# A change to a kernel

A Trainium2 kernel in Tile for eight cores. Each change is traced through the code before it is run; then its result is given, and at the end why.

## The inputs

From the reference program:

~~~python
kernel_name = 'mk_flamingo_gated_d1_seqx_r4_0f1a32'
~~~

The reference program's inputs, by name, type and shape, before any split over the cores:

~~~text
x: bfloat16 [2, 1024, 256]
ctx_1024: bfloat16 [2, 77, 256]
g_xattn: bfloat16 [1]
g_ffn: bfloat16 [1]
L0_xattn_Wq: bfloat16 [256, 256]
L0_xattn_bq: bfloat16 [256]
L0_xattn_Wk: bfloat16 [256, 256]
L0_xattn_bk: bfloat16 [256]
L0_xattn_Wv: bfloat16 [256, 256]
L0_xattn_bv: bfloat16 [256]
L0_xattn_Wo: bfloat16 [256, 256]
L0_xattn_bo: bfloat16 [256]
L0_ffn_w_gate: bfloat16 [704, 256]
L0_ffn_w_up: bfloat16 [704, 256]
L0_ffn_w_down: bfloat16 [256, 704]
~~~

## The kernel

This version passes the check below.

~~~python
import concourse.bass as bass
import concourse.tile as tile
from concourse import mybir
F32 = mybir.dt.float32
BF = mybir.dt.bfloat16
F16 = mybir.dt.float16
U16 = mybir.dt.uint16
A = mybir.AluOpType
AF = mybir.ActivationFunctionType
AX = mybir.AxisListType
GROUPS = [list(range(8))]
RND = 1.5 * 2.0**32
QS = 2.0**14
def input_shard_spec():
    return {
        "x": ("core_a", ("core_b", "hbm"), None),
        "ctx_1024": ("core_a", None, None),
        "L0_ffn_w_gate": (("core_a", "core_b", "hbm"), None),
        "L0_ffn_w_up": (("core_a", "core_b", "hbm"), None),
        "L0_ffn_w_down": (("core_a", "core_b", "hbm"), None),
    }
def kernel(tc, ins, outs):
    nc = tc.nc
    v, s, g, t, sy = nc.vector, nc.scalar, nc.gpsimd, nc.tensor, nc.sync
    x = ins["x"][:, :, :].rearrange("o (t p) d -> p (o t) d", p=128)
    out = outs[0][:, :, :].flatten().rearrange("(r t p d) -> t p r d", t=2, p=128, d=256)
    lowp = nc.allow_low_precision(reason="bf16 quantization scales")
    GH = [list(range(0, 6)), list(range(6, 12)), list(range(12, 16))]
    GB = [0, 96, 160]
    with (
        tc.tile_pool(name="sb", bufs=1) as P,
        tc.tile_pool(name="w2", bufs=2) as P2,
        tc.tile_pool(name="ps", bufs=1, space=bass.MemoryType.PSUM) as PS,
        lowp,
    ):
        def mm(o, l, r, start=True, stop=True, **kw):
            t.matmul(o, lhsT=l, rhs=r, start=start, stop=stop, **kw)
        def mmx(o, l, r, start=False):
            mm(o, l, r, start=start, stop=True, skip_group_check=True)
        def T(shape, dt, name):
            return PS.tile(shape, dt, name=name, tag="T", bufs=3)
        def B(shape, dt, name):
            return PS.tile(shape, dt, name=name, tag="S", bufs=2)
        def wload(eng, nm):
            w = P.tile([128, 2, 256], BF, name=nm)
            eng.dma_start(w[:], ins["L0_xattn_" + nm][:, :].rearrange("(k p) d -> p k d", p=128))
            return w
        rows = P.tile([128, 4, 256], BF, name="rows")
        def bload(eng, i, nm):
            eng.dma_start(rows[:, i, :], ins["L0_xattn_" + nm][:].unsqueeze(0).broadcast_to([128, 256]))
        xs = P.tile([128, 2, 256], BF, name="xs")
        ctx = P.tile([128, 256], BF, name="ctx")
        wgu = P.tile([128, 2, 256], BF, name="wgu")
        wd = P.tile([128, 352], BF, name="wd")
        gl = P.tile([128, 2], BF, name="gl")
        sy.dma_start(xs[:], x)
        s.dma_start(ctx[:77, :], ins["ctx_1024"][:, :, :].rearrange("o p d -> p (o d)"))
        wk = wload(sy, "Wk")
        bload(g, 0, "bk")
        wq = wload(s, "Wq")
        bload(g, 1, "bq")
        sy.dma_start(wgu[:88, 0, :], ins["L0_ffn_w_gate"][:, :])
        sy.dma_start(wgu[:88, 1, :], ins["L0_ffn_w_up"][:, :])
        wv = wload(sy, "Wv")
        for h in range(2):
            sy.dma_start(wd[32 * h : 32 * h + 32, :], ins["L0_ffn_w_down"][:, 352 * h : 352 * h + 352])
        sy.dma_start(gl[:, 0:1], ins["g_xattn"][:].unsqueeze(0).broadcast_to([128, 1]))
        sy.dma_start(gl[:, 1:2], ins["g_ffn"][:].unsqueeze(0).broadcast_to([128, 1]))
        wo = wload(sy, "Wo")
        ident = P.tile([128, 128], BF, name="ident")
        g.memset(ident[:], 0.0)
        g.affine_select(out=ident[:], in_=ident[:], compare_op=A.not_equal, fill=1.0, base=0, pattern=[[-1, 128]], channel_multiplier=1)
        kT = P.tile([128, 3, 77], BF, name="kT")
        v.memset(kT[96:128], 1.0)
        c128 = P.tile([128, 128], BF, name="c128")
        v.memset(c128[:], 1.0 / 128)
        mxp = P.tile([128, 6, 128], BF, name="mxp")
        v.memset(mxp[:], 0.0)
        vaug = P.tile([128, 16, 17], BF, name="vaug")
        v.memset(vaug[:], 1.0)
        v.memset(wd[64:128, :], 0.0)
        pw = P.tile([128, 2], F32, name="pw")
        v.memset(pw[:, 0:1], -0.5)
        v.memset(pw[:, 1:2], 0.5)
        kk = P.tile([128, 2], F32, name="kk")
        v.memset(kk[:, 0:1], 1.0)
        v.memset(kk[:, 1:2], 1e-24 * QS * QS)
        mask = P.tile([128, 6, 77], BF, name="mask")
        g.memset(mask[:], 1.0)
        g.affine_select(out=mask[:96], in_=mask[:96], compare_op=A.is_ge, fill=0.0, base=0, pattern=[[-16, 6], [0, 77]], channel_multiplier=1)
        g.affine_select(out=mask[:96], in_=mask[:96], compare_op=A.is_ge, fill=0.0, base=15, pattern=[[16, 6], [0, 77]], channel_multiplier=-1)
        g.affine_select(out=mask[96:128], in_=mask[96:128], compare_op=A.is_equal, fill=0.0, base=0, pattern=[[-1, 6], [0, 77]], channel_multiplier=1)
        bload(g, 2, "bv")
        bload(g, 3, "bo")
        mv1 = P.tile([128, 2, 2], F32, name="mv1")
        r1 = P.tile([128, 2, 1], F32, name="r1")
        ve1 = P.tile([128, 2, 1], F32, name="ve1")
        xn = P.tile([128, 2, 256], BF, name="xn")
        for tt in range(2):
            st = P2.tile([128, 6], F32, name="st")
            v.bn_stats(st[:], xs[:, tt, :])
            v.bn_aggr(mv1[:, tt, :], st[:])
        v.tensor_scalar(ve1[:], mv1[:, :, 1:2], 1e-5, 1.0, A.add, A.mult)
        g.tensor_tensor(r1[:], ve1[:], pw[:, 0:1].unsqueeze(1).broadcast_to([128, 2, 1]), A.pow)
        for tt in range(2):
            v.tensor_scalar(xn[:, tt, :], xs[:, tt, :], mv1[:, tt, 0:1], r1[:, tt, :], A.subtract, A.mult)
        pt = T([128, 2, 128], BF, "pt")
        for k in range(2):
            t.transpose(pt[:, k, :77], ctx[:77, k * 128 : k * 128 + 128], ident[:77, :77])
        ctxT = P.tile([128, 2, 77], BF, name="ctxT")
        s.copy(ctxT[:], pt[:, :, :77])
        pk = T([128, 3, 77], F32, "pk")
        for gi in range(3):
            ms = slice(GB[gi], GB[gi] + 96)
            for k in range(2):
                mm(pk[:96, gi, :], wk[:, k, ms], ctxT[:, k, :], start=(k == 0), stop=False)
            mm(pk[:96, gi, :], rows[:, 0, ms], c128[:, :77], start=False)
        s.copy(kT[:96], pk[:96])
        kmask = P.tile([128, 16, 77], BF, name="kmask")
        for gi in range(3):
            n, h0 = len(GH[gi]), GH[gi][0]
            v.tensor_tensor(kmask[:, h0 : h0 + n], kT[:, gi, :].unsqueeze(1).broadcast_to([128, n, 77]), mask[:, 6 - n :], A.mult)
        pb = T([128, 3], F32, "pb")
        for gi in range(3):
            mm(pb[:96, gi : gi + 1], rows[:, 1, GB[gi] : GB[gi] + 96], c128[:, 0:1])
        bqc = P.tile([128, 3], F32, name="bqc")
        s.copy(bqc[:96], pb[:96])
        xnT = P.tile([128, 2, 256], BF, name="xnT")
        for tt in range(2):
            px = T([128, 2, 128], BF, "px")
            for k in range(2):
                t.transpose(px[:, k, :], xn[:, tt, k * 128 : k * 128 + 128], ident[:])
            (v.tensor_copy if tt else s.copy)(xnT[:, :, tt * 128 : tt * 128 + 128], px[:])
        qT = P.tile([128, 3, 256], BF, name="qT")
        for gi in range(3):
            pq = T([128, 256], F32, "pq")
            for k in range(2):
                mm(pq[:96], wq[:, k, GB[gi] : GB[gi] + 96], xnT[:, k, :], start=(k == 0), stop=(k == 1))
            if gi == 1:
                v.tensor_scalar(qT[:96, gi, :], pq[:96], bqc[:96, gi : gi + 1], None, A.add)
            else:
                s.activation(qT[:96, gi, :], pq[:96], AF.Identity, bias=bqc[:96, gi : gi + 1], scale=1.0)
        def quant(src_red, src_j, np_, n, nb, guard, tag):
            am = P2.tile([128, n, nb], F32, name="am_" + tag)
            v.tensor_reduce(am[:np_], src_red, axis=AX.X, op=A.max, apply_absolute_value=True)
            sc = P2.tile([128, n, nb], BF, name="sc_" + tag)
            v.tensor_scalar(sc[:np_], am[:np_], QS / 6.0, guard, A.mult, A.max)
            iv = P2.tile([128, n, nb], BF, name="iv_" + tag)
            v.reciprocal(iv[:np_], sc[:np_])
            q = P2.tile([128, n, 16, nb], F16, name="q_" + tag)
            v.tensor_tensor(q[:np_], src_j, iv[:np_].unsqueeze(2).broadcast_to([np_, n, 16, nb]), A.mult)
            qi = P2.tile([128, n, 16, nb], F16, name="qi_" + tag)
            v.tensor_scalar(qi[:np_].bitcast(U16), q[:np_].bitcast(U16), RND, -RND, A.add, A.add)
            o = P2.tile([128, n, 16, nb], BF, name="o_" + tag)
            v.tensor_tensor(o[:np_], qi[:np_], sc[:np_].unsqueeze(2).broadcast_to([np_, n, 16, nb]), A.mult)
            return o
        evg = P.tile([128, 8, 4, 88], BF, name="evg")
        evd = P.tile([128, 8, 4, 64], BF, name="evd")
        mg = P.tile([128, 4, 88], BF, name="mg")
        md = P.tile([128, 4, 64], BF, name="md")
        tg = P.tile([128, 2], F32, name="tg")
        def gu_quant():
            og = quant(wgu[:88].rearrange("p u (b j) -> p u b j", j=16), wgu[:88].rearrange("p u (b j) -> p u j b", j=16), 88, 2, 16, 1e-12 * QS, "g")
            pg = T([128, 4, 88], BF, "pg")
            ogf = og[:88].rearrange("p u j b -> p u (j b)")
            for u in range(2):
                for k in range(2):
                    t.transpose(pg[:, 2 * u + k, :], ogf[:, u, k * 128 : k * 128 + 128], ident[:88, :88])
            s.activation(mg[:], pg[:], AF.Copy, scale=-1.0)
        def d_quant():
            od = quant(
                wd[:].rearrange("p (o b j) -> p o b j", o=1, j=16),
                wd[:].rearrange("p (o b j) -> p o j b", o=1, j=16), 128, 1, 22, 1e-12 * QS, "d")
            pd = T([128, 4, 128], BF, "pd")
            odf = od[:].rearrange("p o j b -> p (o j b)")
            for k in range(4):
                t.transpose(pd[:88, k, :], odf[:, k * 88 : k * 88 + 88], ident[:])
            s.activation(md[:88], pd[:88, :, :64], AF.Copy, scale=tg[:88, 1:2])
        def gather():
            with tc.collective(replica_groups=GROUPS, shared_outs=[evg[:], evd[:88]], sems=2) as cc:
                i0 = cc.remote_dma_broadcast_einops(evg[:], mg[:], remote_sem=cc.sems[0], repeat="R p k f -> S p R k f")
                i1 = cc.remote_dma_broadcast_einops(evd[:88], md[:88], remote_sem=cc.sems[1], repeat="R p k f -> S p R k f")
                cc.wait_inc(cc.sems[0], i0, acquire=[evg[:]])
                cc.wait_inc(cc.sems[1], i1, acquire=[evd[:88]])
        c128g = P.tile([128, 128], BF, name="c128g")
        x1 = PS.tile([128, 2, 256], F32, name="x1", tag="X1", bufs=1)
        def v_proj():
            s.activation(tg[:], gl[:], AF.Tanh)
            pv = T([128, 256], F32, "pv")
            for k in range(2):
                mm(pv[:77, :], ctxT[:, k, :], wv[:, k, :], start=(k == 0), stop=False)
            mm(pv[:77, :], c128[:, :77], rows[:, 2, :], start=False)
            s.copy(vaug[:77, :, :16], pv[:77, :].rearrange("p (h d) -> p h d", h=16))
        def x1_base():
            s.activation(c128g[:], c128[:], AF.Copy, scale=tg[:, 0:1])
            mmx(x1[:], ident[:], xs[:], start=True)
            mmx(x1[:], c128g[:], rows[:, 3, :].unsqueeze(1).broadcast_to([128, 2, 256]))
        sms, exs, avs, obs = {}, {}, {}, {}
        units = [(tt, gi) for tt in range(2) for gi in range(3)]
        def att_a(u):
            tt, gi = units[u]
            ts_, n, h0 = slice(tt * 128, tt * 128 + 128), len(GH[gi]), GH[gi][0]
            sm = T([128, n, 77], F32, "sm")
            mm(sm[:], qT[:96, gi, ts_], kmask[:96, h0 : h0 + n, :])
            c = 96 + 6 - n
            v.tensor_reduce(mxp[:, u, c : c + n], sm[:], axis=AX.X, op=A.max, negate=True)
        def att_b(u):
            tt, gi = units[u]
            ts_, n, h0 = slice(tt * 128, tt * 128 + 128), len(GH[gi]), GH[gi][0]
            pm = T([128, 128], BF, "pm")
            t.transpose(pm[:], mxp[:, u, :], ident[:])
            v.tensor_copy(qT[96:128, gi, ts_], pm[96:128, :])
            ss = B([128, 8, 128], F32, "ss")
            for i in range(n):
                mm(ss[:77, i, :], kmask[:, h0 + i, :], qT[:, gi, ts_])
            ex = P2.tile([128, 6, 128], BF, name="ex")
            s.activation(ex[:77, :n], ss[:77, :n], AF.Exp, scale=0.25)
            exs[u] = ex
        def att_c(u):
            tt, gi = units[u]
            n, h0 = len(GH[gi]), GH[gi][0]
            if gi == 0:
                avs[tt] = T([128, 16, 17], F32, "av")
            for i in range(n):
                mm(avs[tt][:, h0 + i, :], exs[u][:77, i, :], vaug[:77, h0 + i, :])
        oT = P.tile([128, 2, 256], BF, name="oT")
        def att_d(tt):
            ts_ = slice(tt * 128, tt * 128 + 128)
            av = avs[tt]
            rs = P2.tile([128, 16, 1], F32, name="rs")
            v.reciprocal(rs[:], av[:, :, 16:17])
            ob = P2.tile([128, 16, 16], BF, name="ob")
            v.scalar_tensor_tensor(ob[:], av[:, :, :16], tg[:, 0:1], rs[:].broadcast_to([128, 16, 16]), A.mult, A.mult)
            po = T([128, 2, 128], BF, "po")
            obf = ob[:].rearrange("p h d -> p (h d)")
            for k in range(2):
                t.transpose(po[:, k, :], obf[:, k * 128 : k * 128 + 128], ident[:])
            s.copy(oT[:, :, ts_], po[:])
            for k in range(2):
                mmx(x1[:, tt, :], oT[:, k, ts_], wo[:, k, :])
        eout = P.tile([128, 2, 8, 256], BF, name="eout")
        rrs, xqTs, hbs, hTs = {}, {}, {}, {}
        def ffn_a(tt):
            st = P2.tile([128, 6], F32, name="st2")
            mv = P2.tile([128, 2], F32, name="mv2")
            v.bn_stats(st[:], x1[:, tt, :])
            v.bn_aggr(mv[:], st[:])
            ve = P2.tile([128, 2], F32, name="ve2")
            v.scalar_tensor_tensor(ve[:], mv[:, 1:2].broadcast_to([128, 2]), 1e-5, kk[:], A.add, A.mult)
            rr = P2.tile([128, 2], F32, name="rr")
            g.tensor_tensor(rr[:], ve[:], pw[:], A.pow)
            rrs[tt] = rr
            cb = P2.tile([128, 16, 16], BF, name="cb")
            s.activation(cb[:], x1[:, tt, :].rearrange("p (b j) -> p j b", j=16), AF.Identity, bias=mv[:, 0:1], scale=-1.0)
            xq = quant(cb[:].rearrange("p j (o b) -> p o b j", o=1), cb[:].unsqueeze(1), 128, 1, 16, rr[:, 1:2], "x")
            pxq = T([128, 2, 128], BF, "pxq")
            xqf = xq[:].rearrange("p o j b -> p (o j b)")
            for k in range(2):
                t.transpose(pxq[:, k, :], xqf[:, k * 128 : k * 128 + 128], ident[:])
            xqT = P2.tile([128, 2, 128], BF, name="xqT")
            s.copy(xqT[:], pxq[:])
            xqTs[tt] = xqT
        def ffn_b(tt, cp):
            gu = B([128, 2, 512], F32, "gu")
            for u in range(2):
                for k in range(2):
                    mm(gu[:, u, :352], xqTs[tt][:, k, :], evg[:, 4 * cp : 4 * cp + 4, 2 * u + k, :], start=(k == 0), stop=(k == 1))
            sg = P2.tile([128, 16, 22], BF, name="sg")
            s.activation(sg[:], gu[:, 0, :352].rearrange("p (b j) -> p j b", j=16), AF.Silu, scale=rrs[tt][:, 0:1])
            hb = P2.tile([128, 1, 16, 22], BF, name="hb")
            v.scalar_tensor_tensor(hb[:, 0], gu[:, 1, :352].rearrange("p (b j) -> p j b", j=16), rrs[tt][:, 0:1], sg[:], A.mult, A.mult)
            hbs[tt, cp] = hb
        def ffn_c(tt, cp):
            hb = hbs[tt, cp]
            hq = quant(hb[:].rearrange("p c j b -> p c b j"), hb[:], 128, 1, 22, 1e-12 * QS, "h")
            ph = T([128, 4, 128], BF, "ph")
            hqf = hq[:].rearrange("p c j b -> p (c j b)")
            for k in range(4):
                t.transpose(ph[:88, k, :], hqf[:, k * 88 : k * 88 + 88], ident[:])
            hT = P2.tile([128, 4, 128], BF, name="hT")
            s.copy(hT[:88], ph[:88])
            for jq in range(4):
                mmx(x1[:, tt, :], hT[:88, jq, :], evd[:88, :, jq, 32 * cp : 32 * cp + 32])
        def tail(tt):
            ot = P2.tile([128, 256], BF, name="ot")
            s.copy(ot[:], x1[:, tt, :])
            with tc.collective(replica_groups=GROUPS, shared_outs=[eout[:, tt]], sems=1) as cc:
                i0 = cc.remote_dma_broadcast_einops(eout[:, tt], ot[:], remote_sem=cc.sems[0], repeat="R p f -> S p R f")
                cc.wait_inc(cc.sems[0], i0, acquire=[eout[:, tt]])
            sy.dma_start(out[tt], eout[:, tt])
        gu_quant()
        att_a(0)
        att_a(1)
        v_proj()
        att_b(0)
        att_a(2)
        x1_base()
        att_b(1)
        att_a(3)
        att_c(0)
        d_quant()
        gather()
        att_b(2)
        att_a(4)
        att_c(1)
        att_b(3)
        att_a(5)
        att_c(2)
        att_d(0)
        att_b(4)
        att_c(3)
        att_b(5)
        ffn_a(0)
        att_c(4)
        att_c(5)
        att_d(1)
        ffn_b(0, 0)
        ffn_a(1)
        ffn_b(0, 1)
        ffn_c(0, 0)
        ffn_b(1, 0)
        ffn_c(0, 1)
        ffn_b(1, 1)
        tail(0)
        ffn_c(1, 0)
        ffn_c(1, 1)
        tail(1)
~~~

## The check

Each version is built for the chip and then run in the instruction-level simulator with its race detector on. The run must end, and the outputs must be finite and agree with the reference within bounds. A version can fail by a data race, a semaphore race, a deadlock, NaN or inf, wrong values, a read of memory that it has not written, or a refusal by the build. The simulator fills memory that was never written with NaN and refuses most reads of bytes that still belong to an earlier tile. Tile gives a tile its slot at its first write; tiles of one tag take their slots in the order in which the code first writes them, while other ready work may be reordered; a deadlock over slots is found when the kernel is built.

## Change 1, to the kernel above

~~~diff
--- before.py
+++ after.py
@@ -8,6 +8,7 @@
 A = mybir.AluOpType
 AF = mybir.ActivationFunctionType
 AX = mybir.AxisListType
+ET = mybir.EngineType
 GROUPS = [list(range(8))]
 RND = 1.5 * 2.0**32
 QS = 2.0**14
@@ -32,6 +33,7 @@
         tc.tile_pool(name="w2", bufs=2) as P2,
         tc.tile_pool(name="ps", bufs=1, space=bass.MemoryType.PSUM) as PS,
         lowp,
+        tc.manual_schedule(engines={ET.DVE, ET.Activation, ET.PE, ET.SP}),
     ):
         def mm(o, l, r, start=True, stop=True, **kw):
             t.matmul(o, lhsT=l, rhs=r, start=start, stop=stop, **kw)
@@ -56,28 +58,25 @@
         sy.dma_start(xs[:], x)
         s.dma_start(ctx[:77, :], ins["ctx_1024"][:, :, :].rearrange("o p d -> p (o d)"))
         wk = wload(sy, "Wk")
-        bload(g, 0, "bk")
-        wq = wload(s, "Wq")
-        bload(g, 1, "bq")
+        wq = wload(sy, "Wq")
+        bload(sy, 0, "bk")
         sy.dma_start(wgu[:88, 0, :], ins["L0_ffn_w_gate"][:, :])
         sy.dma_start(wgu[:88, 1, :], ins["L0_ffn_w_up"][:, :])
+        bload(sy, 1, "bq")
         wv = wload(sy, "Wv")
         for h in range(2):
             sy.dma_start(wd[32 * h : 32 * h + 32, :], ins["L0_ffn_w_down"][:, 352 * h : 352 * h + 352])
+        bload(sy, 2, "bv")
         sy.dma_start(gl[:, 0:1], ins["g_xattn"][:].unsqueeze(0).broadcast_to([128, 1]))
         sy.dma_start(gl[:, 1:2], ins["g_ffn"][:].unsqueeze(0).broadcast_to([128, 1]))
         wo = wload(sy, "Wo")
-        ident = P.tile([128, 128], BF, name="ident")
-        g.memset(ident[:], 0.0)
-        g.affine_select(out=ident[:], in_=ident[:], compare_op=A.not_equal, fill=1.0, base=0, pattern=[[-1, 128]], channel_multiplier=1)
+        bload(sy, 3, "bo")
+        c128 = P.tile([128, 128], BF, name="c128")
+        v.memset(c128[:], 1.0 / 128)
         kT = P.tile([128, 3, 77], BF, name="kT")
         v.memset(kT[96:128], 1.0)
-        c128 = P.tile([128, 128], BF, name="c128")
-        v.memset(c128[:], 1.0 / 128)
-        mxp = P.tile([128, 6, 128], BF, name="mxp")
-        v.memset(mxp[:], 0.0)
         vaug = P.tile([128, 16, 17], BF, name="vaug")
-        v.memset(vaug[:], 1.0)
+        v.memset(vaug[:, :, 16:17], 1.0)
         v.memset(wd[64:128, :], 0.0)
         pw = P.tile([128, 2], F32, name="pw")
         v.memset(pw[:, 0:1], -0.5)
@@ -85,54 +84,64 @@
         kk = P.tile([128, 2], F32, name="kk")
         v.memset(kk[:, 0:1], 1.0)
         v.memset(kk[:, 1:2], 1e-24 * QS * QS)
+        eps = P.tile([128, 1], F32, name="eps")
+        v.memset(eps[:], 1e-5)
+        ident = P.tile([128, 128], BF, name="ident")
+        g.memset(ident[:], 0.0)
+        g.affine_select(out=ident[:], in_=ident[:], compare_op=A.not_equal, fill=1.0, base=0, pattern=[[-1, 128]], channel_multiplier=1)
+        m6 = P.tile([128, 6, 1], BF, name="m6")
+        g.memset(m6[:], 1.0)
+        g.affine_select(out=m6[:96], in_=m6[:96], compare_op=A.is_ge, fill=0.0, base=0, pattern=[[-16, 6], [0, 1]], channel_multiplier=1)
+        g.affine_select(out=m6[:96], in_=m6[:96], compare_op=A.is_ge, fill=0.0, base=15, pattern=[[16, 6], [0, 1]], channel_multiplier=-1)
+        g.affine_select(out=m6[96:128], in_=m6[96:128], compare_op=A.is_equal, fill=0.0, base=0, pattern=[[-1, 6], [0, 1]], channel_multiplier=1)
+        mxp = P.tile([128, 6, 128], BF, name="mxp")
+        g.memset(mxp[:], 0.0)
         mask = P.tile([128, 6, 77], BF, name="mask")
-        g.memset(mask[:], 1.0)
-        g.affine_select(out=mask[:96], in_=mask[:96], compare_op=A.is_ge, fill=0.0, base=0, pattern=[[-16, 6], [0, 77]], channel_multiplier=1)
-        g.affine_select(out=mask[:96], in_=mask[:96], compare_op=A.is_ge, fill=0.0, base=15, pattern=[[16, 6], [0, 77]], channel_multiplier=-1)
-        g.affine_select(out=mask[96:128], in_=mask[96:128], compare_op=A.is_equal, fill=0.0, base=0, pattern=[[-1, 6], [0, 77]], channel_multiplier=1)
-        bload(g, 2, "bv")
-        bload(g, 3, "bo")
+        s.copy(mask[:], m6[:].broadcast_to([128, 6, 77]))
         mv1 = P.tile([128, 2, 2], F32, name="mv1")
         r1 = P.tile([128, 2, 1], F32, name="r1")
-        ve1 = P.tile([128, 2, 1], F32, name="ve1")
+        ln1 = P.tile([128, 2, 1], F32, name="ln1")
         xn = P.tile([128, 2, 256], BF, name="xn")
         for tt in range(2):
             st = P2.tile([128, 6], F32, name="st")
             v.bn_stats(st[:], xs[:, tt, :])
             v.bn_aggr(mv1[:, tt, :], st[:])
-        v.tensor_scalar(ve1[:], mv1[:, :, 1:2], 1e-5, 1.0, A.add, A.mult)
-        g.tensor_tensor(r1[:], ve1[:], pw[:, 0:1].unsqueeze(1).broadcast_to([128, 2, 1]), A.pow)
-        for tt in range(2):
-            v.tensor_scalar(xn[:, tt, :], xs[:, tt, :], mv1[:, tt, 0:1], r1[:, tt, :], A.subtract, A.mult)
         pt = T([128, 2, 128], BF, "pt")
         for k in range(2):
             t.transpose(pt[:, k, :77], ctx[:77, k * 128 : k * 128 + 128], ident[:77, :77])
         ctxT = P.tile([128, 2, 77], BF, name="ctxT")
         s.copy(ctxT[:], pt[:, :, :77])
-        pk = T([128, 3, 77], F32, "pk")
+        s.activation(ln1[:], mv1[:, :, 1:2], AF.Ln, bias=eps[:], scale=1.0)
+        s.activation(r1[:], ln1[:], AF.Exp, scale=-0.5)
+        for tt in range(2):
+            v.tensor_scalar(xn[:, tt, :], xs[:, tt, :], mv1[:, tt, 0:1], r1[:, tt, :], A.subtract, A.mult)
+        pk = T([128, 3, 78], F32, "pk")
         for gi in range(3):
             ms = slice(GB[gi], GB[gi] + 96)
             for k in range(2):
-                mm(pk[:96, gi, :], wk[:, k, ms], ctxT[:, k, :], start=(k == 0), stop=False)
-            mm(pk[:96, gi, :], rows[:, 0, ms], c128[:, :77], start=False)
-        s.copy(kT[:96], pk[:96])
+                mm(pk[:96, gi, :77], wk[:, k, ms], ctxT[:, k, :], start=(k == 0), stop=False)
+            mm(pk[:96, gi, :77], rows[:, 0, ms], c128[:, :77], start=False)
+        s.copy(kT[:96], pk[:96, :, :77])
         kmask = P.tile([128, 16, 77], BF, name="kmask")
-        for gi in range(3):
+        def make_kmask(gi):
             n, h0 = len(GH[gi]), GH[gi][0]
             v.tensor_tensor(kmask[:, h0 : h0 + n], kT[:, gi, :].unsqueeze(1).broadcast_to([128, n, 77]), mask[:, 6 - n :], A.mult)
+        make_kmask(0)
+        xnT = P.tile([128, 2, 256], BF, name="xnT")
+        for tt in range(2):
+            px = T([128, 2, 128], BF, "px")
+            for k in range(2):
+                t.transpose(px[:, k, :], xn[:, tt, k * 128 : k * 128 + 128], ident[:])
+            (v.tensor_copy if tt else s.copy)(xnT[:, :, tt * 128 : tt * 128 + 128], px[:])
         pb = T([128, 3], F32, "pb")
         for gi in range(3):
             mm(pb[:96, gi : gi + 1], rows[:, 1, GB[gi] : GB[gi] + 96], c128[:, 0:1])
         bqc = P.tile([128, 3], F32, name="bqc")
         s.copy(bqc[:96], pb[:96])
-        xnT = P.tile([128, 2, 256], BF, name="xnT")
-        for tt in range(2):
-            px = T([128, 2, 128], BF, "px")
-            for k in range(2):
-                t.transpose(px[:, k, :], xn[:, tt, k * 128 : k * 128 + 128], ident[:])
-            (v.tensor_copy if tt else s.copy)(xnT[:, :, tt * 128 : tt * 128 + 128], px[:])
+        make_kmask(1)
+        make_kmask(2)
         qT = P.tile([128, 3, 256], BF, name="qT")
-        for gi in range(3):
+        def q_proj(gi):
             pq = T([128, 256], F32, "pq")
             for k in range(2):
                 mm(pq[:96], wq[:, k, GB[gi] : GB[gi] + 96], xnT[:, k, :], start=(k == 0), stop=(k == 1))
@@ -140,27 +149,34 @@
                 v.tensor_scalar(qT[:96, gi, :], pq[:96], bqc[:96, gi : gi + 1], None, A.add)
             else:
                 s.activation(qT[:96, gi, :], pq[:96], AF.Identity, bias=bqc[:96, gi : gi + 1], scale=1.0)
-        def quant(src_red, src_j, np_, n, nb, guard, tag):
+        def quant(src_red, src_j, np_, n, nb, guard, tag, eng=v):
             am = P2.tile([128, n, nb], F32, name="am_" + tag)
             v.tensor_reduce(am[:np_], src_red, axis=AX.X, op=A.max, apply_absolute_value=True)
+            yield
             sc = P2.tile([128, n, nb], BF, name="sc_" + tag)
             v.tensor_scalar(sc[:np_], am[:np_], QS / 6.0, guard, A.mult, A.max)
+            yield
             iv = P2.tile([128, n, nb], BF, name="iv_" + tag)
             v.reciprocal(iv[:np_], sc[:np_])
+            yield
             q = P2.tile([128, n, 16, nb], F16, name="q_" + tag)
-            v.tensor_tensor(q[:np_], src_j, iv[:np_].unsqueeze(2).broadcast_to([np_, n, 16, nb]), A.mult)
+            eng.tensor_tensor(q[:np_], src_j, iv[:np_].unsqueeze(2).broadcast_to([np_, n, 16, nb]), A.mult)
+            yield
             qi = P2.tile([128, n, 16, nb], F16, name="qi_" + tag)
-            v.tensor_scalar(qi[:np_].bitcast(U16), q[:np_].bitcast(U16), RND, -RND, A.add, A.add)
+            eng.tensor_scalar(qi[:np_].bitcast(U16), q[:np_].bitcast(U16), RND, -RND, A.add, A.add)
+            yield
             o = P2.tile([128, n, 16, nb], BF, name="o_" + tag)
-            v.tensor_tensor(o[:np_], qi[:np_], sc[:np_].unsqueeze(2).broadcast_to([np_, n, 16, nb]), A.mult)
+            eng.tensor_tensor(o[:np_], qi[:np_], sc[:np_].unsqueeze(2).broadcast_to([np_, n, 16, nb]), A.mult)
+            yield
             return o
         evg = P.tile([128, 8, 4, 88], BF, name="evg")
         evd = P.tile([128, 8, 4, 64], BF, name="evd")
         mg = P.tile([128, 4, 88], BF, name="mg")
         md = P.tile([128, 4, 64], BF, name="md")
         tg = P.tile([128, 2], F32, name="tg")
+        DQ = v
         def gu_quant():
-            og = quant(wgu[:88].rearrange("p u (b j) -> p u b j", j=16), wgu[:88].rearrange("p u (b j) -> p u j b", j=16), 88, 2, 16, 1e-12 * QS, "g")
+            og = yield from quant(wgu[:88].rearrange("p u (b j) -> p u b j", j=16), wgu[:88].rearrange("p u (b j) -> p u j b", j=16), 88, 2, 16, 1e-12 * QS, "g")
             pg = T([128, 4, 88], BF, "pg")
             ogf = og[:88].rearrange("p u j b -> p u (j b)")
             for u in range(2):
@@ -168,9 +184,9 @@
                     t.transpose(pg[:, 2 * u + k, :], ogf[:, u, k * 128 : k * 128 + 128], ident[:88, :88])
             s.activation(mg[:], pg[:], AF.Copy, scale=-1.0)
         def d_quant():
-            od = quant(
+            od = yield from quant(
                 wd[:].rearrange("p (o b j) -> p o b j", o=1, j=16),
-                wd[:].rearrange("p (o b j) -> p o j b", o=1, j=16), 128, 1, 22, 1e-12 * QS, "d")
+                wd[:].rearrange("p (o b j) -> p o j b", o=1, j=16), 128, 1, 22, 1e-12 * QS, "d", DQ)
             pd = T([128, 4, 128], BF, "pd")
             odf = od[:].rearrange("p o j b -> p (o j b)")
             for k in range(4):
@@ -184,8 +200,14 @@
                 cc.wait_inc(cc.sems[1], i1, acquire=[evd[:88]])
         c128g = P.tile([128, 128], BF, name="c128g")
         x1 = PS.tile([128, 2, 256], F32, name="x1", tag="X1", bufs=1)
+        def tanh_g():
+            eg = P.tile([128, 2], F32, name="eg")
+            s.activation(eg[:], gl[:], AF.Exp, scale=2.0)
+            ei = P.tile([128, 2], F32, name="ei")
+            v.tensor_scalar(eg[:], eg[:], 1.0, None, A.add)
+            v.reciprocal(ei[:], eg[:])
+            v.tensor_scalar(tg[:], ei[:], -2.0, 1.0, A.mult, A.add)
         def v_proj():
-            s.activation(tg[:], gl[:], AF.Tanh)
             pv = T([128, 256], F32, "pv")
             for k in range(2):
                 mm(pv[:77, :], ctxT[:, k, :], wv[:, k, :], start=(k == 0), stop=False)
@@ -240,11 +262,13 @@
                 mmx(x1[:, tt, :], oT[:, k, ts_], wo[:, k, :])
         eout = P.tile([128, 2, 8, 256], BF, name="eout")
         rrs, xqTs, hbs, hTs = {}, {}, {}, {}
-        def ffn_a(tt):
+        def ln2(tt):
             st = P2.tile([128, 6], F32, name="st2")
             mv = P2.tile([128, 2], F32, name="mv2")
             v.bn_stats(st[:], x1[:, tt, :])
+            yield
             v.bn_aggr(mv[:], st[:])
+            yield
             ve = P2.tile([128, 2], F32, name="ve2")
             v.scalar_tensor_tensor(ve[:], mv[:, 1:2].broadcast_to([128, 2]), 1e-5, kk[:], A.add, A.mult)
             rr = P2.tile([128, 2], F32, name="rr")
@@ -252,7 +276,8 @@
             rrs[tt] = rr
             cb = P2.tile([128, 16, 16], BF, name="cb")
             s.activation(cb[:], x1[:, tt, :].rearrange("p (b j) -> p j b", j=16), AF.Identity, bias=mv[:, 0:1], scale=-1.0)
-            xq = quant(cb[:].rearrange("p j (o b) -> p o b j", o=1), cb[:].unsqueeze(1), 128, 1, 16, rr[:, 1:2], "x")
+            yield
+            xq = yield from quant(cb[:].rearrange("p j (o b) -> p o b j", o=1), cb[:].unsqueeze(1), 128, 1, 16, rr[:, 1:2], "x")
             pxq = T([128, 2, 128], BF, "pxq")
             xqf = xq[:].rearrange("p o j b -> p (o j b)")
             for k in range(2):
@@ -260,7 +285,7 @@
             xqT = P2.tile([128, 2, 128], BF, name="xqT")
             s.copy(xqT[:], pxq[:])
             xqTs[tt] = xqT
-        def ffn_b(tt, cp):
+        def gate_up(tt, cp):
             gu = B([128, 2, 512], F32, "gu")
             for u in range(2):
                 for k in range(2):
@@ -270,17 +295,30 @@
             hb = P2.tile([128, 1, 16, 22], BF, name="hb")
             v.scalar_tensor_tensor(hb[:, 0], gu[:, 1, :352].rearrange("p (b j) -> p j b", j=16), rrs[tt][:, 0:1], sg[:], A.mult, A.mult)
             hbs[tt, cp] = hb
-        def ffn_c(tt, cp):
+        def h_quant(tt, cp):
             hb = hbs[tt, cp]
-            hq = quant(hb[:].rearrange("p c j b -> p c b j"), hb[:], 128, 1, 22, 1e-12 * QS, "h")
+            hq = yield from quant(hb[:].rearrange("p c j b -> p c b j"), hb[:], 128, 1, 22, 1e-12 * QS, "h")
+            hTs[tt, cp] = hq
+        def h_tr(tt, cp):
             ph = T([128, 4, 128], BF, "ph")
-            hqf = hq[:].rearrange("p c j b -> p (c j b)")
+            hqf = hTs[tt, cp][:].rearrange("p c j b -> p (c j b)")
             for k in range(4):
                 t.transpose(ph[:88, k, :], hqf[:, k * 88 : k * 88 + 88], ident[:])
             hT = P2.tile([128, 4, 128], BF, name="hT")
             s.copy(hT[:88], ph[:88])
+            hTs[tt, cp] = hT
+        def down(tt, cp):
             for jq in range(4):
-                mmx(x1[:, tt, :], hT[:88, jq, :], evd[:88, :, jq, 32 * cp : 32 * cp + 32])
+                mmx(x1[:, tt, :], hTs[tt, cp][:88, jq, :], evd[:88, :, jq, 32 * cp : 32 * cp + 32])
+        def run(gen, n=99):
+            for _ in range(n):
+                if next(gen, 0) == 0:
+                    return
+        def both(a, b):
+            la = lb = 1
+            while la or lb:
+                la = la and next(a, 0) != 0
+                lb = lb and next(b, 0) != 0
         def tail(tt):
             ot = P2.tile([128, 256], BF, name="ot")
             s.copy(ot[:], x1[:, tt, :])
@@ -288,40 +326,62 @@
                 i0 = cc.remote_dma_broadcast_einops(eout[:, tt], ot[:], remote_sem=cc.sems[0], repeat="R p f -> S p R f")
                 cc.wait_inc(cc.sems[0], i0, acquire=[eout[:, tt]])
             sy.dma_start(out[tt], eout[:, tt])
-        gu_quant()
+        gq, dq = gu_quant(), d_quant()
+        q_proj(0)
+        run(gq, 3)
+        q_proj(1)
         att_a(0)
+        q_proj(2)
         att_a(1)
+        run(gq, 1)
         v_proj()
         att_b(0)
+        run(gq, 1)
         att_a(2)
+        att_b(1)
+        run(gq)
+        att_c(0)
+        att_a(3)
+        tanh_g()
+        att_b(2)
         x1_base()
-        att_b(1)
-        att_a(3)
-        att_c(0)
-        d_quant()
-        gather()
-        att_b(2)
+        att_c(1)
         att_a(4)
-        att_c(1)
+        run(dq, 3)
         att_b(3)
-        att_a(5)
         att_c(2)
         att_d(0)
+        att_a(5)
+        run(dq)
+        gather()
+        l0 = ln2(0)
+        run(l0, 1)
         att_b(4)
+        run(l0, 2)
         att_c(3)
         att_b(5)
-        ffn_a(0)
+        run(l0)
         att_c(4)
         att_c(5)
         att_d(1)
-        ffn_b(0, 0)
-        ffn_a(1)
-        ffn_b(0, 1)
-        ffn_c(0, 0)
-        ffn_b(1, 0)
-        ffn_c(0, 1)
-        ffn_b(1, 1)
+        gate_up(0, 0)
+        l1 = ln2(1)
+        run(l1, 3)
+        gate_up(0, 1)
+        both(l1, h_quant(0, 0))
+        gate_up(1, 0)
+        h_tr(0, 0)
+        down(0, 0)
+        h01 = h_quant(0, 1)
+        run(h01, 2)
+        gate_up(1, 1)
+        both(h01, h_quant(1, 0))
+        h_tr(0, 1)
+        down(0, 1)
+        h_tr(1, 0)
+        run(h_quant(1, 1))
         tail(0)
-        ffn_c(1, 0)
-        ffn_c(1, 1)
+        down(1, 0)
+        h_tr(1, 1)
+        down(1, 1)
         tail(1)
~~~

### Trace

1. The hunks in diff order.
- `ET` is added, and `tc.manual_schedule(engines={ET.DVE, ET.Activation, ET.PE, ET.SP})` is entered; gpsimd is not listed.
- The row loads and `Wq` move to the sync queue.
- Constants move: `vaug` gets only column 16 set, and `eps`, `m6` are new. `mxp` is cleared on gpsimd, and `mask` is an ACT copy of `m6`.
- LN1's pow becomes Ln then Exp. `pk` becomes [128, 3, 78], and `kmask` and `qT` production becomes functions.
- `quant` becomes a generator with six yields; `gu_quant`, `d_quant`, `ln2` and `h_quant` become generators too.
- `tanh_g` replaces the Tanh; `ffn_c` splits into `h_quant`, `h_tr` and `down`; `run` and `both` are added.
- The calling order at the bottom is rewritten. It touches tag T (3 slots), tag S (2 slots), and the P2 tags (2 slots each).

2. Constants: does `vaug` have a hole? `v.memset(vaug[:, :, 16:17], 1.0)` writes column 16, and `s.copy(vaug[:77, :, :16], ...)` writes the rest on partitions 0..76. The only read is `vaug[:77, h0 + i, :]`, so every byte is covered. `m6` is set whole by `g.memset(m6[:], 1.0)` before its selects, and `s.copy(mask[:], m6[:].broadcast_to([128, 6, 77]))` writes all 128 partitions of `mask`. Head offset 6 - n still lines up with column 96 + 6 - n in `mxp`. These hold.

3. Does the arithmetic change a value? exp(-0.5 * ln(var + 1e-5)) equals the old power -0.5. `tanh_g` gives 1 - 2/(exp(2g) + 1), which is tanh(g). `tg` is read by `x1_base`, by `att_d` and by the last ACT line of `d_quant`; the code calls `tanh_g()` before `x1_base()`, `att_d(0)` and the closing `run(dq)`. No stale name is left.

4. `pk[:96, gi, :77]` covers columns 0..76 of a row of 78 floats, 936 B for three rows, within a 2 KiB bank. The copy reads `pk[:96, :, :77]`, so column 77 is never read. PSUM totals are unchanged: T takes three banks, S takes 2 x 4 KiB, which is four banks, and X1 takes one. That is eight of eight.

5. The drivers: `run(gen, n)` calls `next(gen, 0)`; a yield returns None, which differs from 0, and exhaustion returns 0. So `run(h01, 2)` issues the abs-max into `am_h` and the scale into `sc_h`, and stops at the second yield. The reciprocal and the multiply `eng.tensor_tensor(q[:np_], src_j, ...)`, which reads `hb` again, are not yet issued. `both` alternates until both generators end.

6. With listed engines in code order, each tag must never need more live tiles than slots at a first write. Tag T first: `av` of tt 0 is written in `att_c(0)` and last read in `att_d(0)`. Between them come `sm` of `att_a(3)`, `pm` of `att_b(2)`, `sm` of `att_a(4)` and `pm` of `att_b(3)`, each read out inside its own function. The second `av` starts in `att_c(3)`, after `att_d(0)`. At most two T tiles live at once here, so three slots suffice.

7. Tag `ex`, two slots: `att_b(0)` and `att_b(1)` fill both; `att_c(0)` reads the first before `att_b(2)`; `att_c(1)` precedes `att_b(3)`; `att_c(2)` precedes `att_b(4)`; `att_c(3)` precedes `att_b(5)`. This closes. Tag S: each `ss` is drained by the Exp in `att_b`, and each `gu` by the Silu and the multiply in `gate_up`.

8. Tag `hb`, two slots, written by `hb = P2.tile([128, 1, 16, 22], BF, name="hb")`. By hand:
- `gate_up(0, 0)`: hb00 takes one slot.
- `gate_up(0, 1)`: hb01 takes the other.
- `both(l1, h_quant(0, 0))`: both reads of hb00 are issued, so it can be released.
- `gate_up(1, 0)`: hb10 takes hb00's slot. Live: hb01, hb10.
- `run(h01, 2)`: only the reduction reads hb01; its multiply is still to come (step 5).
- `gate_up(1, 1)`: hb11 needs a slot, while hb01 and hb10 are both held.

9. Can either be released before hb11's write? hb01's remaining reader is the fourth piece of `h01`, issued in `both(h01, h_quant(1, 0))`, after `gate_up(1, 1)`. hb10's readers are all in `h_quant(1, 0)`, in that same later call. All of those reads are on `v`, because `quant` defaults to `eng=v` and `h_quant` passes no engine. The write of hb11 is also on `v`: `v.scalar_tensor_tensor(hb[:, 0], ...)`. DVE is in the manual set, so the multiply sits behind the write on one queue, and the write waits for a release that only the multiply, or later instructions, can give. That is a cycle on one engine.

10. Could another engine or a reorder free it? The Trainium skill (PSUM page) describes VectorE's queue as strict FIFO, so hardware does not pull the multiply ahead. Before the change `ffn_c(0, 1)` finished its reads before `ffn_b(1, 1)`, so at most two `hb` were live. The definition of `manual_schedule` is not printed; its name and engine set indicate that code order is kept, and the cycle rests on that.

11. Remaining `_h` tags: `h01` and `h_quant(1, 0)` hold two of each. `h_quant(1, 1)` runs after `h_tr(0, 1)` and `h_tr(1, 0)` have read their `o` tiles. `rr` has two tiles for two slots. None of these adds a third.

12. `gather()` comes after `run(gq)` and `run(dq)`, so `mg` and `md` are written first; `down` reads `evd` only after the gather's acquires. No fault there.

13. Weighing: one fault, the third live `hb` at `gate_up(1, 1)`. It does not depend on timing, since the order is fixed on one engine, and a slot deadlock is met at the build, before any simulation. The forecast is a deadlock over slots, the remaining doubt being how strictly the manual schedule holds DVE to code order.

Verdict before the run: it deadlocks (chance of passing: 6 in 100).

### Result

The version deadlocked.

~~~text
concourse.bass_interp.DeadlockException: Deadlock detected!
Tile hb_543 (needed by I-544, InstTensorScalarPtr from kernel.py::296) is waiting for a slot of tag 'hb' (without tag= or offset=, a tile's tag is its name) of pool 'w2' (bufs=2); all of that tag's slots are held by hb_481, hb_519.
If the tiles on a line above must be live at the same time, raise bufs= for their tag or give some of them another tag.
Core 0, ins I-546, InstReciprocal from kernel.py::160 deadlocked waiting for instruction I-544, InstTensorScalarPtr from kernel.py::296 to start in instruction I-546
Core 0, ins I-548, InstTensorReduce from kernel.py::154 deadlocked waiting for instruction I-546, InstReciprocal from kernel.py::160 to start in instruction I-548
Core 0, ins I-550, InstTensorTensor from kernel.py::163 deadlocked waiting for instruction I-546, InstReciprocal from kernel.py::160 to complete in instruction I-550
Core 0, ins I-550, InstTensorTensor from kernel.py::163 deadlocked waiting for instruction I-548, InstTensorReduce from kernel.py::154 to start in instruction I-550
Core 0, ins I-552, InstTensorScalarPtr from kernel.py::157 deadlocked waiting for instruction I-548, InstTensorReduce from kernel.py::154 to complete in instruction I-552
Core 0, ins I-552, InstTensorScalarPtr from kernel.py::157 deadlocked waiting for instruction I-550, InstTensorTensor from kernel.py::163 to start in instruction I-552
Core 0, ins I-554, InstTensorScalarPtr from kernel.py::166 deadlocked waiting for instruction I-550, InstTensorTensor from kernel.py::163 to complete in instruction I-554
Core 0, ins I-554, InstTensorScalarPtr from kernel.py::166 deadlocked waiting for instruction I-552, InstTensorScalarPtr from kernel.py::157 to start in instruction I-554
Core 0, ins I-556, InstReciprocal from kernel.py::160 deadlocked waiting for instruction I-552, InstTensorScalarPtr from kernel.py::157 to complete in instruction I-556
Core 0, ins I-556, InstReciprocal from kernels/tile_own_a0e218b
~~~

## Trying a fix

Steps 8 and 9 found this: hb_543, written by I-544 in `gate_up(1, 1)`, finds both slots held by hb_481 and hb_519, whose remaining reads, beginning behind reciprocal I-546, follow on DVE. Tag `hb` needs a third slot; that keeps the new calling order, unlike moving the calls.

~~~diff
--- before.py
+++ after.py
@@ -293,5 +293,5 @@
             sg = P2.tile([128, 16, 22], BF, name="sg")
             s.activation(sg[:], gu[:, 0, :352].rearrange("p (b j) -> p j b", j=16), AF.Silu, scale=rrs[tt][:, 0:1])
-            hb = P2.tile([128, 1, 16, 22], BF, name="hb")
+            hb = P2.tile([128, 1, 16, 22], BF, name="hb", tag="hb", bufs=3)
             v.scalar_tensor_tensor(hb[:, 0], gu[:, 1, :352].rearrange("p (b j) -> p j b", j=16), rrs[tt][:, 0:1], sg[:], A.mult, A.mult)
             hbs[tt, cp] = hb
~~~

Three `hb` tiles are live at most: the first is fully read before `gate_up(1, 0)`, and hb11 is the last one made. The extra slot costs 704 bytes per partition, small beside a 208 KiB budget. A recount of `o_h`, `hT`, `ex`, `rr`, S and T finds no other tag over its slots. The remaining risk is a race or value fault that the deadlock hid, which the trace gives no sign of. Chance of passing: 88 in 100.

The patched version passed the check.

The run confirms that a third `hb` slot lets the build finish and that no hidden fault shows in the check; the patched version was not run on a chip. The patch cures the fault for the check. It keeps the whole calling order and gives up only 704 bytes per partition. Another place, which no run tested, is `run(h01, 2)`: with 4 there, hb01's last read comes before `gate_up(1, 1)`.

## Why change 1 failed

The rule comes from the text of the check and from the message: a tile takes its slot at its first write, so every earlier tile whose last read is not yet possible still counts against `bufs`. DVE, listed in `manual_schedule`, keeps code order, so a read placed behind the waiting write cannot free a slot for it. In the original kernel `ffn_c(0, 1)` stood whole before `ffn_b(1, 1)`, so at most two `hb` lived.

On a chip. The build stops while the instructions are being ordered, so no program exists and nothing reaches a chip.

The trace in hindsight. Steps 8 and 9 decided it, and the message bears them out.

Step 10 rested on the unprinted `manual_schedule`. The result settles that doubt: the reciprocal that the code places after the write of hb11 waits for that write to start. The patched version keeps that order and passes with one more slot.

The counts recheck: six yields, 936 B, eight banks, and the multiply as the fourth piece. The trace named no second fault, and the passing run shows none.

To carry over. When a helper becomes a generator stopped partway under a manual schedule, count for each tag the tiles whose last read is still unissued at every new first write. Where the count reaches `bufs`, one of those last reads must be able to run without waiting for the new write, either through its data or through the order kept on an engine. A read placed after the write on the same listed engine cannot.
